# A change to a kernel

A Trainium2 kernel in raw Bass. Each change is traced through the code before it is run; then its result is given, and at the end why.

## The inputs

From the reference program:

~~~python
kernel_name = 'mk_decoder_postln_d1_seqx_r8_4ce92a'
~~~

The reference program's inputs, by name, type and shape:

~~~text
x: float32 [16, 64, 256]
ctx_512: float32 [16, 64, 64]
L0_attn_slope_rate: float32 [16, 1, 1]
L0_attn_w_qkv: float32 [256, 6144]
L0_attn_w_gate: float32 [256, 2048]
L0_attn_w_out: float32 [2048, 256]
L0_attn_rms_weight: float32 [2048]
L0_xattn_Wc: float32 [256, 256]
L0_xattn_bc: float32 [256]
L0_ffn_Wg: float32 [8, 256]
L0_ffn_w1: float32 [8, 704, 256]
L0_ffn_w3: float32 [8, 704, 256]
L0_ffn_w2: float32 [8, 256, 704]
~~~

## The kernel

This version passes the check below. Parts that the changes do not touch are left out, as marked.

~~~python
from contextlib import ExitStack
import concourse.bass as bass
import concourse.mybir as mybir
from concourse.alu_op_type import AluOpType as ALU
ACT = mybir.ActivationFunctionType
F32 = mybir.dt.float32
F32R = mybir.dt.float32r
I32 = mybir.dt.int32
U32 = mybir.dt.uint32
AX_X = mybir.AxisListType.X
P = 128
BATCHES, SEQ, HID = 16, 64, 256
T = BATCHES * SEQ
KT = HID // P
TT = T // P
H, D = 16, 128
# ... lines 17 to 23 left out
VW = 2 * HD + 2
ROWS = 32
NR = P // ROWS
E, INTER = 8, 704
ITILES = -(-INTER // P)
HB = INTER // 2
# ... lines 30 to 36 left out
HPAD = ITILES * P
MIN_TILES = 2 * T // P
MAX_TILES = MIN_TILES + E - 1
# ... lines 40 to 42 left out
def decoder_layer(nc, d):
    with ExitStack() as ctx:
# ... lines 45 to 48 left out
        def sem(name):
            return ctx.enter_context(nc.semaphore(name))
# ... lines 51 to 54 left out
        ones = sb("ones", [P, P])
        before = sb("before", [P, P])
# ... lines 57 to 75 left out
        z2 = [sb(f"z2_{i}", [P, HID]) for i in range(2)]
        xo = sb("xo", [P, HID])
        x2 = sb("x2", [P, TT, HID])
        st2 = sb("st2", [P, TT, 6])
        mv2 = sb("mv2", [P, TT, 2])
# ... lines 81 to 83 left out
        wc = sb("wc", [P, KT, HID])
# ... lines 85 to 89 left out
        rs2 = sb("rs2", [P, TT])
# ... lines 91 to 95 left out
        base = sb("base", [P, E])
        best_at = sb("best_at", [P, TT, E], U32)
        chosen = sb("chosen", [P, TT, 2])
        pick = sb("pick", [P, TT, 2, E])
        sofar = sb("sofar", [P, TT + 1, 2, E])
        slot_f = sb("slot_f", [P, TT, 2])
        far = sb("far", [P, E])
        hop_of = sb("hop_of", [P, TT, 2])
        pos_of = sb("pos_of", [P, TT, 2, E])
        slot_of = sb("slot_of", [P, TT, 2], U32)
        slot = [sb(f"slot{i}", [P, TT], U32) for i in range(2)]
        lower = sb("lower", [P, TT])
        upper = sb("upper", [P, TT])
        ratio = sb("ratio", [P, TT])
        w_best = [sb(f"w_best{i}", [P, TT]) for i in range(2)]
        w_part = sb("w_part", [P, 4, TT])
        weight = [sb(f"weight{i}", [P, TT]) for i in range(2)]
        counts = sb("counts", [P, E])
        more = sb("more", [P, E, TT])
        tiles_of = sb("tiles_of", [P, E])
# ... lines 116 to 131 left out
        steps = sb("steps", [P, 2], I32)
# ... lines 133 to 173 left out
        hid = sb("hid", [P, HPAD])
# ... lines 175 to 183 left out
        sc_all = ctx.enter_context(nc.psum_tensor("ps_qkgv", [P, NR, 512], F32))
        ps_q, ps_k, ps_g, ps_v = (sc_all[:, r, :] for r in range(NR))
        ps_s, ps_o, ps_y0, ps_y1 = (psum(n) for n in ("ps_s", "ps_o", "ps_y0", "ps_y1"))
# ... lines 187 to 218 left out
        s_kz, s_vz = sem("k_zeroed"), sem("v_zeroed")
        s_kl, s_cl, s_wl = sem("k_loaded"), sem("ctx_loaded"), sem("cross_weights_loaded")
        s_va = sem("v_arranged")
        s_pms, s_ms, s_rms = sem("squares_summed"), sem("mean_square"), sem("rms_ready")
        s_z1, s_b1, s_m1, s_e1, s_r1 = sem("z1"), sem("bn1"), sem("mv1"), sem("eps_and_root1"), sem("off1_ready")
        s_x1, s_x1b = sem("x1_ready"), sem("x1_plus_bias")
        s_z2, s_b2, s_m2, s_e2, s_r2 = sem("z2"), sem("bn2"), sem("mv2"), sem("eps_and_root2"), sem("off2_ready")
        s_x2 = sem("x2_ready")
        s_x1t, s_x1T = sem("x1_turned"), sem("x1T_ready")
        s_sc, s_mx, s_sub, s_pe = sem("cross_scores"), sem("row_max"), sem("max_off"), sem("exp_done")
        s_pr = sem("sum_inverse")
        s_pt, s_pT = [sem(f"prob_turned{i}") for i in range(2)], [sem(f"probT_ready{i}") for i in range(2)]
        s_pvx, s_xo = sem("cross_values"), sem("xo_ready")
        s_xot, s_xoT, s_wcd = sem("xo_turned"), sem("xoT_ready"), sem("wc_done")
        s_x2t, s_x2T, s_rt = sem("x2_turned"), sem("x2T_ready"), sem("router_done")
        s_sort, s_at, s_ch, s_pk2 = sem("logits_sorted"), sem("places_found"), sem("choice_numbers"), sem("choice_made")
        s_both, s_cnt, s_pos = sem("choices_added"), sem("rows_counted"), sem("slot_found")
        s_slots, s_scat, s_ordered = sem("slots_ready"), sem("rows_scattered"), sem("slots_ordered")
        s_tot, s_r, s_w = sem("totals_counted"), sem("table_step"), sem("weight_step")
        s_dif, s_rexp = sem("logit_difference"), sem("ratio_ready")
        s_seen = sem("stores_seen")
        s_row, s_tab = sem("row_table"), sem("tile_tables")
# ... lines 241 to 252 left out
        s_yd, s_yr = sem("one_and_outputs_done"), sem("y_copied")
# ... lines 254 to 257 left out
        ps_sc = [sc_all[:, r, :] for r in range(NR)]
        ps_pt = [ps_s, ps_o]
        ps_x1, ps_x = ps_y0, ps_y1
        block = ctx.enter_context(nc.Block())
# ... lines 262 to 270 stand in the diff
            stage(2, 0, True, True, True)
            with eng.Fori(3, last, 2) as i:
                stage(i, 1, True, True, True)
                stage(i + 1, 0, True, True, True)
            stage(last, 1, True, True, True)
            with eng.If(even > 0):
                stage(last + 1, 0, True, True, True)
                stage(last + 2, 1, True, False, True)
                stage(last + 3, 0, False, False, True)
            with eng.Else():
                stage(last + 1, 0, True, False, True)
                stage(last + 2, 1, False, False, True)
        def later(i, n):
            return i >= n if isinstance(i, int) else n <= 3
        def one(t, i):
            return t[0:1, i:i + 1] if isinstance(i, int) else t[0:1, bass.ds(i, 1)]
        @block.sync
        def _(sp):
# ... lines 289 to 304 left out
            def fill_x(i):
                share = x_sorted.rearrange("(c p t) n -> c p t n", c=PAIRS, p=P)
                sp.dma_start(share[i, :, :, :],
                             zero[:, None, :].to_broadcast([P, E * TT // PAIRS, HID])).then_inc(s_xz, 16)
            def fill_y(t0, t1):
                sp.dma_start(y_sorted.rearrange("(t p) n -> p t n", p=P)[:, t0:t1, :],
                             zero[:, None, :].to_broadcast([P, t1 - t0, HID])).then_inc(s_yz, 16)
            def cross_loads(n):
                if n == 6:
                    sp.dma_start(k_all[:, :, :, :].rearrange("p b f n -> p b (f n)"),
                                 zero[:, None, :].to_broadcast([P, BATCHES, 2 * P])).then_inc(s_kz, 16)
# ... lines 316 to 334 left out
                if n == 17:
                    sp.dma_start(wc[:, :, :], d["wcT"].rearrange("(k p) n -> p k n", p=P)).then_inc(s_wl, 16)
                    sp.dma_start(wg[:, :, :], d["wgT"].rearrange("(k p) n -> p k n", p=P)).then_inc(s_wl, 16)
                    sp.dma_start(bc[:, :], d["bc"].to_broadcast([P, HID])).then_inc(s_wl, 16)
# ... lines 339 to 379 left out
            sp.dma_start(acc[:, :, :], zero[:, None, :].to_broadcast([P, TT, HID])).then_inc(s_zero, 16)
# ... lines 381 to 384 left out
            def load_expert(e):
                for w, of in ((w_h, wf_hi), (w_l, wf_lo)):
                    for c in range(4):
                        cols = slice(c * PART, (c + 1) * PART)
                        sp.dma_start(w[:, e % SLOTS, cols].bitcast(F32),
                                     of[:, e * WF + c * PART:e * WF + (c + 1) * PART]).then_inc(s_ew, 16)
# ... lines 391 to 400 left out
            for e in range(SLOTS, E):
                free = sp.value_load(free_at[0:1, e - SLOTS:e - SLOTS + 1], min_val=1, max_val=MAX_TILES + 1)
                sp.wait_ge(s_yd, free)
# ... lines 404 to 410 left out
        def _(act):
            act.dma_start(slope[:, :], d["slope"].to_broadcast([P, H])).then_inc(s_slope, 16)
            act.wait_ge(s_arg, 1)
            nc.scalar.activation(decay[:, :, :], decay[:, :, :], ACT.Exp, scale=-1.0).then_inc(s_exp, 1)
# ... lines 415 to 429 left out
            def step(it, s, first):
# ... lines 431 to 449 left out
                nc.scalar.activation(tg[par][:, :], ps_g[:, :], ACT.Tanh, scale=0.5).then_inc(s_g, 1)
# ... lines 451 to 469 left out
            for hh in range(2):
                rows = slice(hh * SEQ, (hh + 1) * SEQ)
# ... lines 472 to 474 left out
            def exponentials(q, f):
                act.wait_ge(s_sub, 2 * q + f + 1)
                heads = prob[q % 2][:, f * XH // 2:(f + 1) * XH // 2, :]
                ins = nc.scalar.activation(heads, heads, ACT.Exp)
                if f == 1:
                    ins.then_inc(s_pe, 1)
# ... lines 481 to 486 left out
            for p in CROSS_STEPS:
                if has(p + 1):
                    prob_copy(p + 1, 0)
                if has(p):
# ... lines 491 to 493 left out
                    nc.scalar.activation(xoT[:, :, :].rearrange("p k t -> p (k t)"),
                                         ps_x[:, 0:HID], ACT.Copy).then_inc(s_xoT, 1)
                if has(p + 1):
                    prob_copy(p + 1, 1)
                if has(p + 3):
                    q = p + 3
# ... lines 500 to 506 stand in the diff
                                         scale=rs2[:, q:q + 1]).then_inc(s_x2, 1)
                if has(p + 2):
                    for f in range(2):
                        exponentials(p + 2, f)
                if has(p + 3):
# ... lines 512 to 514 left out
                    nc.scalar.activation(x1T[(p + 3) % 2][:, :, :].rearrange("p k t -> p (k t)"),
                                         ps_o[:, 0:HID], ACT.Copy, scale=HD ** -0.5).then_inc(s_x1T, 1)
                if has(p - 1):
                    act.wait_ge(s_x2t, p)
                    if p >= 2:
                        act.wait_ge(s_rt, p - 1)
                    nc.scalar.activation(x2T[:, :, :].rearrange("p k t -> p (k t)"),
# ... lines 522 to 527 stand in the diff
                return act.value_load(one(row, i), min_val=0, max_val=E * T - P)
            first_rows = [row_at(i) for i in range(2)]
            act.wait_ge(s_scat, 2 * TT * 16)
            for i in range(2):
                load_tile(first_rows[i], i)
            act.wait_ge(s_dif, 1)
            nc.scalar.activation(ratio[:, :], ratio[:, :], ACT.Exp).then_inc(s_rexp, 1)
            def expert_stage(i, par, h, t, y):
# ... lines 536 to 548 left out
                if t:
# ... lines 550 to 552 left out
                    nc.scalar.activation(xt_h[nxt][:, :, :].rearrange("p k t -> p (k t)"), ps_x1[:, 0:HID], ACT.Copy
# ... lines 554 to 557 left out
                if h:
                    act.wait_ge(s_ht, i + 1)
                    if later(i, 2):
                        act.wait_ge(s_yd, i)
                    nc.scalar.activation(hidT_h[par][:, 0:4, :].rearrange("p k t -> p (k t)"), ps_s[:, :], ACT.Copy
# ... lines 563 to 569 stand in the diff
                           allow_small_or_imprecise_dtypes=True).then_inc(s_dist, 1)
            nc.gpsimd.memset(visible[:, :], 1.0).then_inc(s_vis, 1)
            pool.wait_ge(s_vis, 1)
            nc.gpsimd.affine_select(out=visible[:, :], in_=visible[:, :], compare_op=ALU.is_ge, fill=0.0,
                                    base=0, pattern=[[1, P]], channel_multiplier=-1).then_inc(s_vis, 1)
# ... lines 575 to 578 left out
            nc.gpsimd.tensor_tensor(dist[:, :], dist[:, :], visible[:, :], ALU.mult).then_inc(s_dist, 1)
            nc.gpsimd.memset(zero[:, :], 0.0).then_inc(s_zt, 1)
            nc.gpsimd.iota(numbers[:, :], pattern=[[1, TABLE]], base=0, channel_multiplier=0,
                           allow_small_or_imprecise_dtypes=True).then_inc(s_rc, 1)
            nc.gpsimd.iota(base[:, :], pattern=[[T, E]], base=0, channel_multiplier=0,
                           allow_small_or_imprecise_dtypes=True).then_inc(s_rc, 1)
            nc.gpsimd.memset(sofar[:, 0, 1, :], 0.0).then_inc(s_rc, 1)
            nc.gpsimd.iota(sofar[:, 0, 0, :], pattern=[[T // P, E]], base=0, channel_multiplier=0,
                           allow_small_or_imprecise_dtypes=True).then_inc(s_rc, 1)
            nc.gpsimd.memset(ident[:, :], 0.0).then_inc(s_cm, 1)
            nc.gpsimd.memset(ones[:, :], 1.0).then_inc(s_cm, 1)
# ... lines 590 to 592 left out
            nc.gpsimd.affine_select(out=ident[:, :], in_=ident[:, :], compare_op=ALU.not_equal, fill=1.0,
                                    base=0, pattern=[[-1, P]], channel_multiplier=1).then_inc(s_const, 1)
            nc.gpsimd.affine_select(out=before[:, :], in_=ones[:, :], compare_op=ALU.is_gt, fill=0.0,
                                    base=0, pattern=[[1, P]], channel_multiplier=-1).then_inc(s_const, 1)
            def add_squares(n, s):
# ... lines 598 to 604 left out
                nc.gpsimd.tensor_tensor(half, half, o_sq[s % 2][:, :], ALU.add).then_inc(s_sqa, 1)
# ... lines 606 to 615 left out
            def inv_root(out, var, eps_ready, done, count, eps):
                if eps is not None:
                    nc.gpsimd.tensor_tensor(var, var, eps, ALU.add).then_inc(eps_ready, 1)
# ... lines 619 to 625 left out
            def scatter(q):
                pool.wait_ge(s_pos, 2 * q + 2)
                nc.gpsimd.tensor_copy(slot_of[:, q, :], slot_f[:, q, :]).then_inc(s_slots, 1)
                pool.wait_ge(s_slots, q + 1)
                if q == 0:
                    pool.wait_ge(s_xz, 16 * PAIRS)
                for k in range(2):
                    pool.indirect_dma_start(
                        out=x_sorted, out_offset=bass.IndirectOffsetOnAxis(ap=slot_of[:, q, k:k + 1], axis=0),
# ... lines 635 to 640 stand in the diff
            for p in CROSS_STEPS:
                if has(p + 3):
                    q = p + 3
                    pool.wait_ge(s_x1, q + 1)
                    nc.gpsimd.tensor_tensor(acc[:, q, :], x_rows[:, q, :], bc[:, :], ALU.add).then_inc(s_x1b, 1)
                if has(p - 3) and p < TT:
                    scatter(p - 3)
                if has(p + 4):
                    pool.wait_ge(s_m1, p + 5)
                    root_and_offset(p + 4, mv1, rs1, off1, s_e1, s_r1)
                if has(p):
                    pool.wait_ge(s_m2, p + 1)
                    root_and_offset(p, mv2, rs2, off2, s_e2, s_r2)
                if has(p - 3) and p >= TT:
                    scatter(p - 3)
            def gather(k, t):
                pool.indirect_dma_start(out=y_got[k][:, t, :], out_offset=None, in_=y_sorted,
                                        in_offset=bass.IndirectOffsetOnAxis(ap=slot[k][:, t:t + 1], axis=0)
                                        ).then_inc(s_ga[t], 16)
            def stored(counts, nth):
                n = [pool.value_load(counts[0:1, par:par + 1], min_val=0, max_val=16 * MAX_TILES)
# ... lines 662 to 664 left out
                nc.gpsimd.tensor_tensor(seen[:, nth - 1:nth], ones[:, 0:1], ones[:, 0:1], ALU.add).then_inc(s_seen, 1)
                pool.wait_ge(s_seen, nth)
            pool.wait_ge(s_tab, 1)
            nc.gpsimd.tensor_tensor(seen[:, 0:1], ones[:, 0:1], ones[:, 0:1], ALU.add).then_inc(s_seen, 1)
            pool.wait_ge(s_ordered, 1)
# ... lines 670 to 681 left out
        def _(dve):
# ... lines 683 to 685 left out
            nc.vector.tensor_tensor(decay[:, :, :], dist[:, None, :].to_broadcast([P, H, P]),
                                    slope[:, :, None].to_broadcast([P, H, P]), ALU.mult).then_inc(s_arg, 1)
            def split_x(c, base):
# ... lines 689 to 691 left out
                dve.wait_ge(s_hi, base)
                nc.vector.tensor_tensor(xl[:, :, toks], x_raw[:, :, toks], xh[:, :, toks],
                                        ALU.subtract).then_inc(s_xs[c], 1)
            def split_a(i, a, base):
                dve.wait_ge(s_wa[a], 16 * i + 16)
                nc.vector.tensor_copy(wa_h[a][:, :, :, :], wa_raw[a][:, :, :, :]).then_inc(s_hi, 1)
                dve.wait_ge(s_hi, base)
                nc.vector.tensor_tensor(wa_l[a][:, :, :, :], wa_raw[a][:, :, :, :], wa_h[a][:, :, :, :],
                                        ALU.subtract).then_inc(s_wasp[a], 1)
            def split_v(i, base):
# ... lines 702 to 704 left out
                dve.wait_ge(s_hi, base)
                nc.vector.tensor_tensor(wv_l[:, :, :], raw, wv_h[:, :, :], ALU.subtract).then_inc(s_wvsp, 1)
            split_x(0, 1)
            dve.wait_ge(s_ah, 1)
            nc.vector.tensor_tensor(wa_l[0][:, :, :, :], wa_raw[0][:, :, :, :], wa_h[0][:, :, :, :],
                                    ALU.subtract).then_inc(s_wasp[0], 1)
            dve.wait_ge(s_ah, 2)
            nc.vector.tensor_tensor(wv_l[:, :, :], wv_raw[:, :, :, :].rearrange("p k a e -> p k (a e)"),
                                    wv_h[:, :, :], ALU.subtract).then_inc(s_wvsp, 1)
            split_x(1, 2)
            dve.wait_ge(s_exp, 1)
            nc.vector.tensor_tensor(decay[:, :, :], decay[:, :, :],
                                    visible[:, None, :].to_broadcast([P, H, P]), ALU.mult).then_inc(s_decay, 1)
            dve.wait_ge(s_small, 16)
            nc.vector.tensor_scalar(rms_w[:, :], rms_w[:, :], 0.5, None, ALU.mult).then_inc(s_half, 1)
            dve.wait_ge(s_half, 1)
            def mask(m, s, it_of, early):
# ... lines 722 to 729 left out
                nc.vector.tensor_tensor(pT[s % 2][:, :].rearrange("p (j i) -> p j i", j=TH),
                                        ps_s[:, :].rearrange("p (j i) -> p j i", j=TH),
                                        head.to_broadcast([P, TH, P]), ALU.mult).then_inc(s_p, 1)
# ... lines 733 to 738 left out
            def low(m, s):
# ... lines 740 to 742 left out
                nc.vector.tensor_tensor(go_l[a][:, toks], go[s % 2][:, :], go_h[a][:, toks],
                                        ALU.subtract).then_inc(s_gl, 1)
            def add_out(i, c):
                for b in range(2):
                    dve.wait_ge(s_y[b], 2 * i + c + 1)
                    part = acc[:, TH * c + 2 * b:TH * c + 2 * b + 2, :].rearrange("p t n -> p (t n)")
                    nc.vector.tensor_tensor(part, part, ps_y[b][:, :], ALU.add).then_inc(s_ya[b], 1)
# ... lines 750 to 768 left out
            def chunk_low(it, s):
# ... lines 770 to 774 left out
                nc.vector.tensor_tensor(wf_l[par][:, :], wf_raw[par][:, :], wf_h[par][:, :],
                                        ALU.subtract).then_inc(s_wfl, 1)
            def scale_out(it):
                dve.wait_ge(s_wo, 16 * it + 16)
                for a in range(2):
                    r = rms_w[:, 2 * it + a:2 * it + a + 1] if isinstance(it, int) \
                        else rms_w[:, bass.ds(2 * it + a, 1)]
                    nc.vector.tensor_scalar(wo_h[:, a, :], wo_raw[:, a, :], r, None, ALU.mult).then_inc(s_woh, 1)
                for a in range(2):
# ... lines 784 to 786 left out
                    ins = nc.vector.scalar_tensor_tensor(out=wo_l[:, a, :], in0=wo_raw[:, a, :], scalar=r,
                                                         in1=wo_h[:, a, :], op0=ALU.mult, op1=ALU.subtract)
                ins.then_inc(s_wosp, 1)
# ... lines 790 to 815 left out
            nc.vector.tensor_scalar(ms[:, :], ps_q[:, 0:TT], 1.0 / (H * D), EPS_RMS, ALU.mult, ALU.add
# ... lines 817 to 820 left out
            dve.wait_ge(s_rms, 1)
            for b in range(2):
                dve.wait_ge(s_ya[b], 2 * PAIRS)
# ... lines 824 to 829 stand in the diff
                    got = ps_x[:, 0:XH // 2 * VW].rearrange("p (j c) -> p j c", c=VW)
                    if p >= 1:
                        dve.wait_ge(s_xo, p)
# ... lines 833 to 835 left out
                    nc.vector.reciprocal(prec[:, :].rearrange("p (j h) -> p j h", h=2), got[:, :, 2 * HD:VW]
                                         ).then_inc(s_pr, 1)
                    dve.wait_ge(s_pr, p + 1)
                    if p >= 1:
                        dve.wait_ge(s_xot, p)
                    tt(xo[:, :].rearrange("p (j h d) -> p j h d", h=2, d=HD),
# ... lines 842 to 854 stand in the diff
                    if q >= 1:
                        dve.wait_ge(s_sub, 2 * q)
                    tred(pmax[:, :].rearrange("p (r c) -> p r c", r=NR),
                         sc_all[:, :, 0:2 * P].rearrange("p r (c t) -> p r c t", t=SEQ), AX_X, ALU.max
# ... lines 859 to 862 left out
                    for f in range(2):
                        tt(prob[q % 2][:, 8 * f:8 * f + 8, :].rearrange("p (r h) t -> p r h t", r=NR),
                           sc_all[:, :, f * P:(f + 1) * P].rearrange("p r (h t) -> p r h t", h=2),
                           pmax[:, :].rearrange("p (r f h) -> p r f h", r=NR, f=2)[:, :, f, :, None]
                           .to_broadcast([P, NR, 2, SEQ]), ALU.subtract).then_inc(s_sub, 1)
                if has(p + 4):
# ... lines 869 to 871 left out
                    nc.vector.scalar_tensor_tensor(out=acc[:, q, :], in0=acc[:, q, :], scalar=rms_r[:, q:q + 1],
                                                   in1=x_rows[:, q, :], op0=ALU.mult, op1=ALU.add).then_inc(s_z1, 1)
# ... lines 874 to 877 left out
                if has(p - 2):
                    q = p - 2
                    dve.wait_ge(s_rt, q + 1)
                    nc.vector.max(best[:, q, :], ps_x1[:, 0:E]).then_inc(s_sort, 1)
                    dve.wait_ge(s_sort, q + 1)
                    nc.vector.max_index(best_at[:, q, :], best[:, q, :], ps_x1[:, 0:E]).then_inc(s_at, 1)
                    dve.wait_ge(s_at, q + 1)
                    tt(pick[:, q, :, :], numbers[:, None, 0:E].to_broadcast([P, 2, E]),
# ... lines 886 to 891 stand in the diff
                    if p >= 2:
                        dve.wait_ge(s_x2, p - 1)
                    tt(z2[p % 2][:, :], ps_x[:, 0:HID], acc[:, p, :], ALU.add).then_inc(s_z2, 1)
                    dve.wait_ge(s_z2, p + 1)
# ... lines 896 to 901 stand in the diff
                ins.then_inc(s_r, 1)
                dve.wait_ge(s_r, made[0])
            ts1 = nc.vector.tensor_scalar
            NT = TABLE
            dve.wait_ge(s_tot, 1)
            table_step(tt(counts[:, :], ps_s[:, 0:E], base[:, :], ALU.subtract))
            table_step(ts1(counts[:, :], counts[:, :], 1.0 / P, None, ALU.mult))
            table_step(tt(more[:, :, :], counts[:, :, None].to_broadcast([P, E, TT]),
                          numbers[:, None, 0:TT].to_broadcast([P, E, TT]), ALU.is_gt))
            table_step(tred(tiles_of[:, :], more[:, :, :], AX_X, ALU.add))
            src = tiles_of
            for i, hop in enumerate((1, 2, 4)):
                dst = run[i % 2]
                nc.vector.tensor_copy(dst[:, 0:hop], src[:, 0:hop])
                table_step(tt(dst[:, hop:], src[:, hop:], src[:, 0:E - hop], ALU.add))
                src = dst
            end = src
            table_step(tt(past[:, :, :], end[:, None, 0:E - 1].to_broadcast([P, NT, E - 1]),
                          numbers[:, :, None].to_broadcast([P, NT, E - 1]), ALU.is_le))
            table_step(ts1(skip[:, :], tiles_of[:, 0:E - 1], -float(P), float(T), ALU.mult, ALU.add))
            table_step(tt(skips[:, :, :], past[:, :, :], skip[:, None, :].to_broadcast([P, NT, E - 1]), ALU.mult))
            table_step(tred(row_f[:, :], skips[:, :, :], AX_X, ALU.add))
            table_step(nc.vector.scalar_tensor_tensor(out=row_f[:, :], in0=numbers[:, :], scalar=float(P),
                                                      in1=row_f[:, :], op0=ALU.mult, op1=ALU.add))
            ts1(row[:, :], row_f[:, :], float(E * T - P), None, ALU.min)
            table_step(ts1(halves_of[:, 0, :], numbers[:, 0:MIN_TILES], 2.0, end[:, E - 1:E], ALU.mult, ALU.is_lt))
            table_step(tred(pairs_f[:, 0:1], halves_of[:, 0, :], AX_X, ALU.add))
            ts1(steps[:, 0:1], pairs_f[:, 0:1], 2.0, -6.0, ALU.mult, ALU.add)
            table_step(nc.vector.scalar_tensor_tensor(out=parity_f[:, :], in0=pairs_f[:, 0:1], scalar=-2.0,
                                                      in1=end[:, E - 1:E], op0=ALU.mult, op1=ALU.add))
            ts1(steps[:, 1:2], parity_f[:, :], 1.0, None, ALU.add).then_inc(s_row, 1)
            table_step(tred(expert[:, :], past[:, :, :], AX_X, ALU.add))
            ts1(wrap[:, :], expert[:, :], 2.0 * SLOTS, -float(SLOTS), ALU.is_ge, ALU.mult)
            table_step(ts1(wrap2[:, :], expert[:, :], float(SLOTS), -float(SLOTS), ALU.is_ge, ALU.mult))
            table_step(tt(wrap[:, :], wrap[:, :], wrap2[:, :], ALU.add))
            tt(place[:, :], expert[:, :], wrap[:, :], ALU.add)
            ts1(need[:, :], expert[:, :], 128.0, 128.0, ALU.mult, ALU.add)
            table_step(ts1(halves_of[:, 1, :], numbers[:, 0:MIN_TILES], 2.0, end[:, E - 2:E - 1],
                           ALU.mult, ALU.is_lt))
            table_step(tred(pairs_f[:, 1:2], halves_of[:, 1, :], AX_X, ALU.add))
            ts1(stores_lo[:, 0:1], pairs_f[:, 1:2], 16.0, None, ALU.mult)
            tt(w_part[:, 0, 0:1], end[:, E - 2:E - 1], pairs_f[:, 1:2], ALU.subtract)
            table_step(tt(w_part[:, 1, 0:1], end[:, E - 1:E], pairs_f[:, 0:1], ALU.subtract))
            ts1(stores_lo[:, 1:2], w_part[:, 0, 0:1], 16.0, None, ALU.mult)
# ... lines 946 to 983 stand in the diff
                        dve.wait_ge(s_si[c], i + 1)
                        if later(i, 1):
                            dve.wait_ge(s_ht, i)
                        tt(hid[:, c * HB:(c + 1) * HB], act_h[:, c * HB:(c + 1) * HB],
                           sc_all[:, 2 * c + 1, 0:HB], ALU.mult).then_inc(s_hm[c], 1)
                if t:
                    dve.wait_ge(s_tH, i + 2)
                    tt(xt_l[1 - par][:, :, :].rearrange("p k t -> p (k t)"), ps_x1[:, 0:HID],
                       xt_h[1 - par][:, :, :].rearrange("p k t -> p (k t)"), ALU.subtract).then_inc(s_tT, 1)
                if y:
                    dve.wait_ge(s_yd, i + 1)
                    if later(i, 3):
                        dve.wait_ge(s_yst[1 - par], 8 * (i - 1) if par else 8 * (i - 2))
                    nc.vector.tensor_copy(y_rows[1 - par][:, :], ps_x[:, 0:HID]).then_inc(s_yr, 1)
                if h:
                    for b, (bank, ks) in enumerate(((ps_s, slice(0, 4)), (ps_o, slice(4, 6)))):
# ... lines 1000 to 1006 stand in the diff
                                               in1=x2[:, t, :], op0=ALU.mult, op1=ALU.add).then_inc(s_c1, 1)
            for t in range(TT):
                dve.wait_ge(s_ga[t], 32)
                dve.wait_ge(s_c1, t + 1)
                nc.vector.scalar_tensor_tensor(out=acc[:, t, :], in0=y_got[1][:, t, :], scalar=weight[1][:, t:t + 1],
                                               in1=acc[:, t, :], op0=ALU.mult, op1=ALU.add).then_inc(s_c2, 1)
# ... lines 1013 to 1016 left out
            for half in range(2):
                dve.wait_ge(s_r3, half + 1)
                for u in range(half * TT // 2, (half + 1) * TT // 2):
                    ts1(acc[:, u, :], acc[:, u, :], mv3[:, u, 0:1], rs3[:, u:u + 1],
                        ALU.subtract, ALU.mult).then_inc(s_x3, 1)
        @block.tensor
        def _(pe):
            mm = nc.tensor.matmul
            def keep_busy(n, out, by, moving):
                for _ in range(n):
                    mm(out, by, moving, start=True, stop=True)
            def project(bank, a, which, c, done, first=False):
# ... lines 1029 to 1032 left out
                for i, (w, x, k) in enumerate(passes):
# ... lines 1034 to 1041 left out
                    ins = mm(bank[:, :], w[:, k, which, :], x[:, k, toks],
                             start=(i == 0), stop=(i == len(passes) - 1))
                ins.then_inc(done, 1)
            def values(n_v, c, part):
# ... lines 1046 to 1048 left out
                for j in range(2):
                    t0 = c * HALF + (2 * part + j) * P
                    for i, (x, w, k) in enumerate(passes):
                        ins = mm(ps_v[:, 2 * j * D:2 * (j + 1) * D], x[:, k, t0:t0 + P], w[:, k, :],
                                 start=(i == 0), stop=(i == len(passes) - 1))
                ins.then_inc(s_pv, 1)
            def scores(m, par):
# ... lines 1056 to 1060 left out
                for j in range(TH):
                    for b in range(per):
                        n = P // per
                        t = slice(j * P + b * n, j * P + (b + 1) * n)
                        ins = mm(ps_s[b * n:(b + 1) * n, t], kT[par][:, t], qT[par][:, t], start=True, stop=True)
                ins.then_inc(s_s, 1)
            def attend(m, s, it_of):
# ... lines 1068 to 1072 left out
                for j in range(TH):
                    t = slice(j * P, (j + 1) * P)
                    ins = mm(ps_o[:, t], v_sb[c][:, j, a, :], pT[s % 2][:, t], start=True, stop=True)
                ins.then_inc(s_o, 1)
            def out_product(i, c):
                pe.wait_ge(s_gl, 4 * i + 3 + c)
                pe.wait_ge(s_wosp, i + 1)
                for b in range(2):
                    if not (isinstance(i, int) and i == 0 and c == 0):
                        pe.wait_ge(s_ya[b], 2 * i + c)
                    for t in range(2):
# ... lines 1084 to 1086 left out
                        for n, (g, w, a) in enumerate(passes):
                            ins = mm(ps_y[b][:, t * HID:(t + 1) * HID], g[:, t0:t0 + P], w[:, a, :],
                                     start=(n == 0), stop=(n == len(passes) - 1))
                    ins.then_inc(s_y[b], 1)
# ... lines 1091 to 1130 left out
            keep_busy(6, ps_q[:, 0:HID], ones[:, :], wc[:, 0, :])
            pe.wait_ge(s_sqa, STEPS)
            for t in range(TT):
                ins = mm(ps_q[:, t:t + 1], sq_acc[:, t * P:(t + 1) * P], ones[:, 0:1], start=True, stop=True)
            ins.then_inc(s_pms, 1)
            out_product(PAIRS - 1, 1)
            pe.wait_ge(s_sq, STEPS)
            pe.wait_ge(s_ya[0], 2 * PAIRS)
            keep_busy(4, ps_s[:, 0:HID], ones[:, :], wc[:, 0, :])
            def turn(bank, src, done, n=KT):
# ... lines 1141 to 1146 stand in the diff
                        pe.wait_ge(s_ya[1], 2 * PAIRS)
                    keep_busy(3, ps_x[:, 0:HID], ones[:, :], wc[:, 0, :])
                if has(p):
                    if p >= 1 and has(p + 2):
                        pe.wait_ge(s_sub, 2 * (p + 2))
                        keep_busy(2, ps_sc[0][:, 2 * P:4 * P], ones[:, :], wc[:, 0, :])
                    if p >= 1:
                        pe.wait_ge(s_z2, p)
# ... lines 1155 to 1158 left out
                    for j in range(XH // 2):
                        f, r = j // NR, j % NR
                        for b in range(2):
                            ins = mm(ps_x[b * SEQ:(b + 1) * SEQ, j * VW:(j + 1) * VW],
                                     probT[f][:, r, b * SEQ:(b + 1) * SEQ],
                                     v_all[:, 2 * p + b, 2 * f + r // 2, :], start=True, stop=True)
                    ins.then_inc(s_pvx, 1)
                if has(p + 2):
# ... lines 1167 to 1172 left out
                    for f in range(2):
                        for b in range(2):
                            for r in range(NR):
                                rows = slice(r * ROWS, (r + 1) * ROWS)
                                cols = slice(b * SEQ, (b + 1) * SEQ)
# ... lines 1178 to 1197 stand in the diff
                    pe.wait_ge(s_x1T, min(q + 2, TT))
                    if p >= 2:
                        pe.wait_ge(s_x2T, p - 1)
                    for b in range(2):
                        turn(ps_pt[b], lambda j: prob[q % 2][:, 8 * b + 2 * j:8 * b + 2 * j + 2, :]
                             .rearrange("p h t -> p (h t)"), s_pt[b], 4)
                if has(p):
                    pe.wait_ge(s_xo, p + 1)
                    turn(ps_x, lambda k: xo[:, k * P:(k + 1) * P], s_xot)
                    if not has(p + 2):
                        keep_busy(1, ps_sc[0][:, 2 * P:4 * P], ones[:, :], wc[:, 0, :])
                if has(p - 2):
                    q = p - 2
# ... lines 1211 to 1221 stand in the diff
                        ins = mm(ps_x[:, 0:HID], xoT[:, k, :], wc[:, k, :], start=(k == 0), stop=(k == KT - 1))
                    ins.then_inc(s_wcd, 1)
                if has(p + 3):
                    q = p + 3
                    pe.wait_ge(s_x1, q + 1)
                    if has(p + 1):
                        pe.wait_ge(s_pT[1], p + 2)
                    elif q >= 1:
                        pe.wait_ge(s_x1T, q)
                    turn(ps_o, lambda k: x_rows[:, q, k * P:(k + 1) * P], s_x1t)
# ... lines 1232 to 1239 stand in the diff
                    else:
                        pe.wait_ge(s_pT[0], TT)
                        if q >= 1:
                            pe.wait_ge(s_x2T, q)
# ... lines 1244 to 1249 stand in the diff
            first_weights = weights_of(0)
            def expert_stage(i, par, h, t, y):
                nxt = 1 - par
                if h:
# ... lines 1254 to 1256 left out
                    for c in range(2):
                        if later(i, 1):
                            pe.wait_ge(s_hm[c], i)
                        for g in range(2):
                            passes = [(x, w, k) for x, w in ((xt_h, w_l), (xt_l, w_h), (xt_h, w_h)) for k in range(KT)]
                            for n, (x, w, k) in enumerate(passes):
                                col = k * 2 * INTER + g * INTER + c * HB
                                ins = mm(sc_all[:, 2 * c + g, 0:HB], x[par][:, k, :],
                                         w[:, bass.ds(at, 1), col:col + HB].rearrange("p a n -> p (a n)"),
                                         start=(n == 0), stop=(n == len(passes) - 1))
                        ins.then_inc(s_h[c], 1)
# ... lines 1268 to 1272 left out
                if y:
# ... lines 1274 to 1280 left out
                    for n, (x, w, k) in enumerate(passes):
                        col = W13 + k * HID
                        ins = mm(ps_x[:, 0:HID], x[nxt][:, k, :],
                                 w[:, bass.ds(at1, 1), col:col + HID].rearrange("p a n -> p (a n)"),
                                 start=(n == 0), stop=(n == len(passes) - 1))
                    ins.then_inc(s_yd, 1)
                if h:
# ... lines 1288 to 1290 left out
                        for b in range(2):
                            pe.wait_ge(s_hT[b], i)
                    for k in range(ITILES):
                        bank, col = (ps_s, k) if k < 4 else (ps_o, k - 4)
# ... lines 1295 to 1301 stand in the diff
    from concourse.bass_utils import run_bass_kernel_spmd
    f = {k: np.ascontiguousarray(v) for k, v in inputs.items()}
    x = f["x"].reshape(T, HID)
    wqkv = f["L0_attn_w_qkv"].reshape(KT, P, 3, H, D)
    wgate = f["L0_attn_w_gate"].reshape(KT, P, 1, H, D)
    wqkg = np.concatenate([wqkv[:, :, 0:2], wgate], axis=2)
    arrays = {
# ... lines 1309 to 1318 left out
        "wf": np.concatenate([
            np.stack([f["L0_ffn_w1"], f["L0_ffn_w3"]], 1).reshape(E, 2 * INTER, KT, P).transpose(0, 3, 2, 1)
# ... lines 1321 to 1338 left out
~~~

## The check

Each version is built for the chip and then run in the instruction-level simulator with its race detector on. The run must end, and the outputs must be finite and agree with the reference within bounds. A version can fail by a data race, a semaphore race, a deadlock, NaN or inf, wrong values, a read of memory that it has not written, or a refusal by the build. The simulator fills memory that was never written with NaN and refuses most reads of bytes that still belong to an earlier tile.

## Change 1, to the kernel above

~~~diff
--- before.py
+++ after.py
@@ -262,9 +262,11 @@
         CROSS_STEPS = range(-4, TT + 3)
         def has(p):
             return 0 <= p < TT
-        def expert_steps(eng, stage):
-            last = eng.value_load(steps[0:1, 0:1], min_val=MIN_TILES - 6, max_val=MAX_TILES - 5) + 3
-            even = eng.value_load(steps[0:1, 1:2], min_val=0, max_val=1)
+        def step_counts(eng):
+            return (eng.value_load(steps[0:1, 0:1], min_val=MIN_TILES - 6, max_val=MAX_TILES - 5) + 3,
+                    eng.value_load(steps[0:1, 1:2], min_val=0, max_val=1))
+        def expert_steps(eng, stage, counts):
+            last, even = counts
             stage(-1, 1, False, True, False)
             stage(0, 0, True, True, False)
             stage(1, 1, True, True, True)
@@ -500,7 +502,7 @@
                     act.wait_ge(s_r1, q + 1)
                     nc.scalar.activation(x_rows[:, q, :], acc[:, q, :], ACT.Identity, bias=off1[:, q:q + 1],
                                          scale=rs1[:, q:q + 1]).then_inc(s_x1, 1)
-                if has(p - 1):
+                if has(p - 1) and p < TT:
                     q = p - 1
                     act.wait_ge(s_r2, q + 1)
                     nc.scalar.activation(x2[:, q, :], z2[q % 2][:, :], ACT.Identity, bias=off2[:, q:q + 1],
@@ -522,6 +524,7 @@
                                          ps_s[:, 0:HID], ACT.Copy).then_inc(s_x2T, 1)
             act.wait_ge(s_yz, 48)
             act.wait_ge(s_row, 1)
+            bounds = step_counts(act)
             def load_tile(r, par):
                 act.dma_start(xt_rows[par][:, :], x_sorted[bass.ds(r, P), :]).then_inc(s_xt[par], 16)
             def row_at(i):
@@ -563,7 +566,7 @@
                                          ).then_inc(s_hTh[0], 1)
                     nc.scalar.activation(hidT_h[par][:, 4:6, :].rearrange("p k t -> p (k t)"), ps_o[:, 0:2 * P],
                                          ACT.Copy).then_inc(s_hTh[1], 1)
-            expert_steps(act, expert_stage)
+            expert_steps(act, expert_stage, bounds)
         @block.gpsimd
         def _(pool):
             nc.gpsimd.iota(dist[:, :], pattern=[[1, P]], base=0, channel_multiplier=-1,
@@ -635,6 +638,8 @@
                         in_=x2[:, q, :], in_offset=None).then_inc(s_scat, 16)
             def root_and_offset(q, mv, rs, off, eps_and_root, done):
                 inv_root(rs[:, q:q + 1], mv[:, q, 1:2], eps_and_root, eps_and_root, 2 * q + 1, eps_ln[:, :])
+                if rs is rs2 and q == TT - 1:
+                    return
                 pool.wait_ge(eps_and_root, 2 * q + 2)
                 nc.gpsimd.tensor_scalar(off[:, q:q + 1], mv[:, q, 0:1], rs[:, q:q + 1], -1.0, ALU.mult, ALU.mult
                                         ).then_inc(done, 1)
@@ -824,6 +829,13 @@
             dve.wait_ge(s_sth[0], 16 * (CHUNKS // 2))
             dve.wait_ge(s_stl[0], 16 * (CHUNKS // 2))
             tt, tred = nc.vector.tensor_tensor, nc.vector.tensor_reduce
+            def slots_of(q):
+                bank = ps_x1 if q < TT - 3 else ps_x
+                dve.wait_ge(s_cnt, q + 1)
+                for k in range(2):
+                    nc.vector.tensor_tensor_reduce(out=pos_of[:, q, k, :], in0=bank[:, E:2 * E],
+                                                   in1=pick[:, q, k, :], scale=1.0, scalar=0.0, op0=ALU.mult,
+                                                   op1=ALU.add, accum_out=slot_f[:, q, k:k + 1]).then_inc(s_pos, 1)
             for p in CROSS_STEPS:
                 if has(p):
                     dve.wait_ge(s_pvx, p + 1)
@@ -842,13 +854,8 @@
                        got[:, :, 0:2 * HD].rearrange("p j (h d) -> p j h d", h=2),
                        prec[:, :].rearrange("p (j h) -> p j h", h=2)[:, :, :, None]
                        .to_broadcast([P, XH // 2, 2, HD]), ALU.mult).then_inc(s_xo, 1)
-                if has(p - 3):
-                    q = p - 3
-                    dve.wait_ge(s_cnt, q + 1)
-                    for k in range(2):
-                        nc.vector.tensor_tensor_reduce(out=pos_of[:, q, k, :], in0=ps_x1[:, E:2 * E],
-                                                       in1=pick[:, q, k, :], scale=1.0, scalar=0.0, op0=ALU.mult,
-                                                       op1=ALU.add, accum_out=slot_f[:, q, k:k + 1]).then_inc(s_pos, 1)
+                if has(p - 3) and has(p):
+                    slots_of(p - 3)
                 if has(p + 2):
                     q = p + 2
                     dve.wait_ge(s_sc, q + 1)
@@ -886,6 +893,8 @@
                        best_at[:, q, 0:2, None].to_broadcast([P, 2, E]), ALU.is_equal).then_inc(s_pk2, 1)
                     dve.wait_ge(s_pk2, q + 1)
                     tt(sofar[:, q + 1, :, :], sofar[:, q, :, :], pick[:, q, :, :], ALU.add).then_inc(s_both, 1)
+                if has(p - 3) and not has(p):
+                    slots_of(p - 3)
                 if has(p):
                     dve.wait_ge(s_wcd, p + 1)
                     dve.wait_ge(s_x1b, p + 1)
@@ -896,6 +905,10 @@
                     nc.vector.bn_stats(st2[:, p, :], z2[p % 2][:, :]).then_inc(s_b2, 1)
                     dve.wait_ge(s_b2, p + 1)
                     nc.vector.bn_aggr(mv2[:, p, :], st2[:, p, :]).then_inc(s_m2, 1)
+                if p == TT - 1:
+                    dve.wait_ge(s_e2, 2 * TT)
+                    nc.vector.tensor_scalar(x2[:, p, :], z2[p % 2][:, :], mv2[:, p, 0:1], rs2[:, p:p + 1],
+                                            ALU.subtract, ALU.mult).then_inc(s_x2, 1)
             made = [0]
             def table_step(ins):
                 made[0] += 1
@@ -946,38 +959,42 @@
             ts1(stores_all[:, 0:1], pairs_f[:, 0:1], 16.0, None, ALU.mult)
             ts1(stores_all[:, 1:2], w_part[:, 1, 0:1], 16.0, None, ALU.mult)
             ts1(free_at[:, :], end[:, :], 1.0, None, ALU.add).then_inc(s_tab, 1)
-            dve.wait_ge(s_pos, 2 * TT)
-            table_step(tt(far[:, :], end[:, :], tiles_of[:, :], ALU.subtract))
-            table_step(nc.vector.scalar_tensor_tensor(out=far[:, :], in0=far[:, :], scalar=float(P), in1=base[:, :],
-                                                      op0=ALU.mult, op1=ALU.subtract))
-            table_step(tt(pos_of[:, :, :, :], pick[:, :, :, :],
-                          far[:, None, None, :].to_broadcast([P, TT, 2, E]), ALU.mult))
-            table_step(tred(hop_of[:, :, :], pos_of[:, :, :, :], AX_X, ALU.add))
-            table_step(tt(hop_of[:, :, :], slot_f[:, :, :], hop_of[:, :, :], ALU.add))
-            tt(slot[0][:, :], hop_of[:, :, 0], hop_of[:, :, 1], ALU.min)
-            tt(slot[1][:, :], hop_of[:, :, 0], hop_of[:, :, 1], ALU.max).then_inc(s_ordered, 1)
-            steps_w = [0]
-            def weight_step(ins):
-                steps_w[0] += 1
-                ins.then_inc(s_w, 1)
-                dve.wait_ge(s_w, steps_w[0])
             tt(ratio[:, :], best[:, :, 1], best[:, :, 0], ALU.subtract).then_inc(s_dif, 1)
-            nc.vector.tensor_copy(chosen[:, :, :], best_at[:, :, 0:2]).then_inc(s_ch, 1)
+            dve.wait_ge(s_row, 1)
+            bounds = step_counts(dve)
+            def order_and_weights():
+                dve.wait_ge(s_pos, 2 * TT)
+                table_step(tt(far[:, :], end[:, :], tiles_of[:, :], ALU.subtract))
+                table_step(nc.vector.scalar_tensor_tensor(out=far[:, :], in0=far[:, :], scalar=float(P), in1=base[:, :],
+                                                          op0=ALU.mult, op1=ALU.subtract))
+                table_step(tt(pos_of[:, :, :, :], pick[:, :, :, :],
+                              far[:, None, None, :].to_broadcast([P, TT, 2, E]), ALU.mult))
+                table_step(tred(hop_of[:, :, :], pos_of[:, :, :, :], AX_X, ALU.add))
+                table_step(tt(hop_of[:, :, :], slot_f[:, :, :], hop_of[:, :, :], ALU.add))
+                tt(slot[0][:, :], hop_of[:, :, 0], hop_of[:, :, 1], ALU.min)
+                tt(slot[1][:, :], hop_of[:, :, 0], hop_of[:, :, 1], ALU.max).then_inc(s_ordered, 1)
+                steps_w = [0]
+                def weight_step(ins):
+                    steps_w[0] += 1
+                    ins.then_inc(s_w, 1)
+                    dve.wait_ge(s_w, steps_w[0])
+                nc.vector.tensor_copy(chosen[:, :, :], best_at[:, :, 0:2]).then_inc(s_ch, 1)
+                dve.wait_ge(s_ch, 2)
+                tt(lower[:, :], chosen[:, :, 0], chosen[:, :, 1], ALU.is_lt)
+                tt(upper[:, :], chosen[:, :, 0], chosen[:, :, 1], ALU.is_gt)
+                dve.wait_ge(s_rexp, 1)
+                weight_step(ts1(w_best[0][:, :], ratio[:, :], 1.0, None, ALU.add))
+                weight_step(nc.vector.reciprocal(w_best[0][:, :], w_best[0][:, :]))
+                weight_step(tt(w_best[1][:, :], w_best[0][:, :], ratio[:, :], ALU.mult))
+                tt(w_part[:, 0, :], w_best[0][:, :], lower[:, :], ALU.mult)
+                tt(w_part[:, 1, :], w_best[1][:, :], upper[:, :], ALU.mult)
+                tt(w_part[:, 2, :], w_best[0][:, :], upper[:, :], ALU.mult)
+                weight_step(tt(w_part[:, 3, :], w_best[1][:, :], lower[:, :], ALU.mult))
+                tt(weight[0][:, :], w_part[:, 0, :], w_part[:, 1, :], ALU.add)
+                weight_step(tt(weight[1][:, :], w_part[:, 2, :], w_part[:, 3, :], ALU.add))
+            nc.vector.memset(counts[:, :], 0.0).then_inc(s_yd, 1)
+            nc.vector.memset(hid[:, INTER:HPAD], 0.0).then_inc(s_ch, 1)
             dve.wait_ge(s_ch, 1)
-            tt(lower[:, :], chosen[:, :, 0], chosen[:, :, 1], ALU.is_lt)
-            tt(upper[:, :], chosen[:, :, 0], chosen[:, :, 1], ALU.is_gt)
-            dve.wait_ge(s_rexp, 1)
-            weight_step(ts1(w_best[0][:, :], ratio[:, :], 1.0, None, ALU.add))
-            weight_step(nc.vector.reciprocal(w_best[0][:, :], w_best[0][:, :]))
-            weight_step(tt(w_best[1][:, :], w_best[0][:, :], ratio[:, :], ALU.mult))
-            tt(w_part[:, 0, :], w_best[0][:, :], lower[:, :], ALU.mult)
-            tt(w_part[:, 1, :], w_best[1][:, :], upper[:, :], ALU.mult)
-            tt(w_part[:, 2, :], w_best[0][:, :], upper[:, :], ALU.mult)
-            weight_step(tt(w_part[:, 3, :], w_best[1][:, :], lower[:, :], ALU.mult))
-            tt(weight[0][:, :], w_part[:, 0, :], w_part[:, 1, :], ALU.add)
-            weight_step(tt(weight[1][:, :], w_part[:, 2, :], w_part[:, 3, :], ALU.add))
-            nc.vector.memset(counts[:, :], 0.0).then_inc(s_yd, 1)
-            weight_step(nc.vector.memset(hid[:, INTER:HPAD], 0.0))
             def expert_stage(i, par, h, t, y):
                 if h:
                     for c in range(2):
@@ -1000,7 +1017,9 @@
                         dve.wait_ge(s_hTh[b], i + 1)
                         tt(hidT_l[par][:, ks, :].rearrange("p k t -> p (k t)"), bank[:, 0:(ks.stop - ks.start) * P],
                            hidT_h[par][:, ks, :].rearrange("p k t -> p (k t)"), ALU.subtract).then_inc(s_hT[b], 1)
-            expert_steps(dve, expert_stage)
+                if isinstance(i, int) and i == 1:
+                    order_and_weights()
+            expert_steps(dve, expert_stage, bounds)
             for t in range(TT):
                 dve.wait_ge(s_ga[t], 16)
                 nc.vector.scalar_tensor_tensor(out=acc[:, t, :], in0=y_got[0][:, t, :], scalar=weight[0][:, t:t + 1],
@@ -1141,6 +1160,23 @@
                 for k in range(n):
                     ins = nc.tensor.transpose(bank[:, k * P:(k + 1) * P], src(k), ident[:, :])
                 ins.then_inc(done, 1)
+            def counts_of(q):
+                bank = ps_x1 if q < TT - 3 else ps_x
+                pe.wait_ge(s_both, q + 1)
+                if q < TT - 3:
+                    pe.wait_ge(s_at, q + 1)
+                else:
+                    pe.wait_ge(s_pos, 2 * q)
+                if q == TT - 1:
+                    pe.wait_ge(s_x2T, TT)
+                    for k in range(2):
+                        ins = mm(ps_s[:, 0:E], ones[:, :], sofar[:, TT, k, :], start=(k == 0), stop=(k == 1))
+                    ins.then_inc(s_tot, 1)
+                for n, (of, rows) in enumerate(((ones, sofar), (before, pick))):
+                    for k in range(2):
+                        ins = mm(bank[:, E:2 * E], of[:, :], rows[:, q, k, :], start=(n == 0 and k == 0),
+                                 stop=(n == 1 and k == 1))
+                ins.then_inc(s_cnt, 1)
             for p in CROSS_STEPS:
                 if p < 0:
                     if p == CROSS_STEPS[0]:
@@ -1178,20 +1214,8 @@
                                 ins = mm(ps_sc[r][cols, f * P:(f + 1) * P], x1T[q % 2][rows, f, cols],
                                          k_all[rows, 2 * q + b, f, :], start=True, stop=True)
                     ins.then_inc(s_sc, 1)
-                if has(p - 3):
-                    q = p - 3
-                    pe.wait_ge(s_both, q + 1)
-                    pe.wait_ge(s_at, min(q + 1, TT))
-                    if q == TT - 1:
-                        pe.wait_ge(s_x2T, TT)
-                        for k in range(2):
-                            ins = mm(ps_s[:, 0:E], ones[:, :], sofar[:, TT, k, :], start=(k == 0), stop=(k == 1))
-                        ins.then_inc(s_tot, 1)
-                    for n, (of, rows) in enumerate(((ones, sofar), (before, pick))):
-                        for k in range(2):
-                            ins = mm(ps_x1[:, E:2 * E], of[:, :], rows[:, q, k, :], start=(n == 0 and k == 0),
-                                     stop=(n == 1 and k == 1))
-                    ins.then_inc(s_cnt, 1)
+                if has(p - 3) and has(p):
+                    counts_of(p - 3)
                 if has(p + 1):
                     q = p + 1
                     pe.wait_ge(s_pe, q + 1)
@@ -1211,11 +1235,14 @@
                     pe.wait_ge(s_x2T, q + 1)
                     if q >= 1:
                         pe.wait_ge(s_at, q)
-                    if q >= 1:
-                        pe.wait_ge(s_pos, 2 * q)
+                        pe.wait_ge(s_pos, 2 * min(q, TT - 3))
                     for k in range(KT):
                         ins = mm(ps_x1[:, 0:E], x2T[:, k, :], wg[:, k, :], start=(k == 0), stop=(k == KT - 1))
                     ins.then_inc(s_rt, 1)
+                if has(p - 3) and not has(p):
+                    if p == TT:
+                        pe.wait_ge(s_z2, TT)
+                    counts_of(p - 3)
                 if has(p):
                     pe.wait_ge(s_xoT, p + 1)
                     for k in range(KT):
@@ -1232,8 +1259,7 @@
                 if has(p - 1):
                     q = p - 1
                     if not has(p):
-                        pe.wait_ge(s_z2, TT)
-                        keep_busy(8, ps_x[:, 0:HID], ones[:, :], wc[:, 0, :])
+                        keep_busy(2, ps_x[:, 0:HID], ones[:, :], wc[:, 0, :])
                     pe.wait_ge(s_x2, q + 1)
                     if has(p + 1):
                         pe.wait_ge(s_pT[0], p + 2)
@@ -1244,6 +1270,7 @@
                     turn(ps_s, lambda k: x2[:, q, k * P:(k + 1) * P], s_x2t)
             keep_busy(14, ps_o[:, 0:HID], ones[:, :], wc[:, 0, :])
             pe.wait_ge(s_tab, 1)
+            bounds = step_counts(pe)
             def weights_of(i):
                 return (pe.value_load(one(need, i), min_val=128, max_val=128 * E),
                         pe.value_load(one(place, i), min_val=0, max_val=SLOTS - 1))
@@ -1295,7 +1322,7 @@
                         ins = nc.tensor.transpose(bank[:, col * P:(col + 1) * P], hid[:, k * P:(k + 1) * P],
                                                   ident[:, :])
                     ins.then_inc(s_ht, 1)
-            expert_steps(pe, expert_stage)
+            expert_steps(pe, expert_stage, bounds)
 def kernel(**inputs):
     import numpy as np
     import concourse.bacc as bacc
~~~

### Trace

1. The hunks, in order. With T=1024 and P=128, TT=8, so `CROSS_STEPS` is -4..10.
   - `step_counts` splits two `value_load`s of `steps` out of `expert_steps`.
   - ACT: the x2 step runs only for p<TT, so q=0..6.
   - ACT, PE and DVE load `bounds` early and pass them in.
   - Pool: `root_and_offset` returns early for rs2 with q=7, so `s_r2` ends at 7.
   - DVE: `slots_of(q)` reads `ps_x1` for q<5 and `ps_x` for q=5,6,7. It runs early for p<=7, and after the top-two block for p=8..10.
   - DVE at p=7 makes x2[:,7] itself, with `s_e2` and `s_x2`.
   - DVE: the slot ordering and weights move into `order_and_weights`, called after expert stage 1. The `hid` memset now signals `s_ch`.
   - PE: `counts_of(q)` has the same bank choice and runs later for p=8..10. The router's `s_pos` wait is capped at 10.
   - PE: the `s_z2` wait at p=8 moves up before `counts_of`, and `keep_busy(8, ps_x...)` becomes `keep_busy(2, ps_x...)`.

2. Early loads. ACT loads after `act.wait_ge(s_row, 1)`. DVE loads after its own added `dve.wait_ge(s_row, 1)`. PE loads after `s_tab`, which DVE raises after the instruction carrying `s_row`. Both columns of `steps` are written ahead of or by the `s_row` instruction. The first column is followed by a `table_step` wait on a later DVE instruction. On PE that order is further covered by the later `table_step` waits before `s_tab`. Nothing wrong appears here.

3. The last x2. Pool raises `s_e2` twice per q, as its count argument `2 * q + 1` and wait `2 * q + 2` show, so `dve.wait_ge(s_e2, 2 * TT)` = 16 covers rs2[:,7]. The early return drops only off2[:,7], whose reader (ACT at p=8) is gone. Mean and rs2 are [P,1] scalars of one dtype (F32, the `sb` default as used), legal on VectorE. z2[1] holds p=7. (z - mean)*rs equals the former scale and offset form.

4. Who raises `s_x2`? ACT raises it for q=0..6 and DVE for q=7. PE at p=7 asks `pe.wait_ge(s_x2, q + 1)` = 7. Is ACT's seventh increment ordered before DVE's? At p=7 ACT issues the xoT copy, then x2[:,6]. DVE's x2[:,7] needs `s_wcd` 8, which needs `s_xoT` 8, and then `s_e2` 16. Its own wait on x2 is only `s_x2` >= 6. Router q=5 gives `s_x2T` 6, from ACT's p=6. None of the printed waits reaches ACT's x2[:,6], so 6 from ACT plus 1 from DVE could satisfy PE's 7. In normal timing ACT comes long before, since `s_r2` 7 is raised by Pool ahead of its q=7 root. This is a possible semaphore race, dependent on schedule.

5. The counts for q=0..4 run at p=3..7 in `ps_x1[:, 8:16]`, with `s_at` q+1. DVE reads them after `s_cnt`. The router for q=5 waits `s_pos` 10 in `2 * min(q, 5)`, so slots 0..4 are read before its `start=True` clears the bank's bits. For q=6 and 7 the cap stays 10, right because later counts no longer sit in `ps_x1`. `s_at` q covers the previous top-two reads.

6. The counts for q=5 run at p=8. PE's order there: router q=6; `pe.wait_ge(s_z2, TT)` = 8, so DVE has finished reading `ps_x[:, 0:HID]` for z2 of p=7; then `counts_of(5)` with `s_both` 6 and `s_pos` 10. Its four matmuls write `ps_x[:, 8:16]`, and the last raises `s_cnt` to 6. The entry to the bank is closed by `s_z2`.

7. What does PE issue next at p=8? `has(p)` and `has(p + 3)` are false. `has(p - 1)` holds with q=7, and `if not has(p):` leads straight to

   `keep_busy(2, ps_x[:, 0:HID], ones[:, :], wc[:, 0, :])`.

   Each of its matmuls has `start=True` and writes columns 0..255 of `ps_x`, which include 8..15. Is there a wait for DVE to have read the counts? The wait that stood here was `s_z2`, now ahead of `counts_of` and concerned with z2 only. The next wait, `s_x2` 8, follows `keep_busy`. So none exists between the `s_cnt` matmul and the overwrite.

8. DVE's side at p=8: first the `has(p - 2)` block for q=6, with `max`, `max_index`, `pick` and `sofar` and their waits. Only then `slots_of(5)`, which waits `s_cnt` 6 and reads `ps_x[:, 8:16]` twice through `in0=bank[:, E:2 * E]`. PE needs none of this before `keep_busy`. The filler matmuls and the two DVE reads touch the same bytes of one bank with no order between them. The PSUM page of the Trainium skill says a TensorE write and a VectorE read of one bank and quadrant at once raise a collision, and that nothing arbitrates. On the likely timing the filler lands first, and `slot_f[:, 5, :]` comes from column sums of `wc` rather than from positions. On every schedule the pair is unordered.

9. Could the bank be another one? `ps_x1, ps_x = ps_y0, ps_y1`, and `bank = ps_x1 if q < TT - 3 else ps_x` with q=5 gives `ps_x` in both helpers. `keep_busy` names `ps_x` too. At p=9 and p=10 `has(p - 1)` is false, so q=6 and q=7 meet no filler, and `s_pos` 12 and 14 guard their overwrites. The fault is at p=8 alone.

10. Totals at q=7 (p=10): `s_x2T` 8 orders the write to `ps_s` after ACT's last copy of it, and `s_tot` is raised as before. DVE's later reads stand behind `dve.wait_ge(s_tot, 1)`.

11. The moved block. `order_and_weights` waits `s_pos` 16, long met. `s_dif` was raised earlier and ACT's ratio comes before its expert stages, so `s_rexp` arrives. `s_ch` is 1 for the `hid` memset and 2 for `chosen`, both on DVE, and the wait for 1 sits before the copy is issued. Pool waits `s_ordered` before the slots are used; DVE reaches it in stage 1 without needing gathers. `s_yd` still gets its first one from DVE's memset before the stages. No cycle shows in these lines.

12. Weighing. The `s_x2` counting in step 4 is a fault possible on some orders. The filler of step 7 against the slot reads of step 8 is unordered on every run, on the same bytes of PSUM, and normally destroys the counts as well. Wrong slots would follow, but the race detector is expected to report the unordered access first. The forecast is a data race on `ps_x` at p=8, with a semaphore race on `s_x2` as the next candidate.

Verdict before the run: it fails with a data race (chance of passing: 5 in 100).

### Result

The version failed with a semaphore race.

~~~text
SemaphoreRace: DVE (I-2206) increments semaphore 173:x2_ready from 7 to 8 and is not ordered after PE (I-3781)'s wait for it >= 7, which can be met by Activation (I-779) (incremented it to 7) and also by this update: on hardware the wait may pass after either.
~~~

## Trying a fix

Step 4 found it: DVE's `x2[:, 7]` raises `s_x2` to 8, unordered after ACT's 7 or PE's `s_x2` >= 7. DVE must wait for ACT's seven. Step 7's `ps_x` filler also needs mending; `ps_sc[0]` is idle then, so PE need not wait for DVE.

~~~diff
--- before.py
+++ after.py
@@ -908,4 +908,5 @@
                 if p == TT - 1:
                     dve.wait_ge(s_e2, 2 * TT)
+                    dve.wait_ge(s_x2, TT - 1)
                     nc.vector.tensor_scalar(x2[:, p, :], z2[p % 2][:, :], mv2[:, p, 0:1], rs2[:, p:p + 1],
                                             ALU.subtract, ALU.mult).then_inc(s_x2, 1)
@@ -1260,5 +1261,5 @@
                     q = p - 1
                     if not has(p):
-                        keep_busy(2, ps_x[:, 0:HID], ones[:, :], wc[:, 0, :])
+                        keep_busy(2, ps_sc[0][:, 2 * P:4 * P], ones[:, :], wc[:, 0, :])
                     pe.wait_ge(s_x2, q + 1)
                     if has(p + 1):
~~~

The wait for 7 puts DVE's increment after all seven of ACT's, the ones that PE's wait counts. ACT's seventh needs `s_r2` 7 from Pool at p=6, not this DVE instruction, so no cycle appears. The filler leaves `ps_x` alone; DVE's last score reads precede `s_pe` 8, which PE waits for at p=6. The main risk is a further fault in the moved slot ordering or in left-out lines. Chance of passing: 85 in 100.

The patched version passed the check.

The run confirms that the two hunks together pass; neither was tested alone, so no run shows the filler's overwrite, and the patched version was not run on a chip. The patch cures the fault. It gives up one overlap: DVE's `x2[:, 7]` may no longer start before ACT's `x2[:, 6]` is done. PE could instead keep the filler in `ps_x` behind `pe.wait_ge(s_pos, 12)`, at the price of a wait for DVE.

## Why change 1 failed

For a wait for at least a count, an increment that it did not count, but that could supply the count in place of one that it counted, is safe only when ordered after the wait, or after the increments that it counted. The message's last clause applies this rule. Before the change ACT alone raised the semaphore, on a queue the Trainium skill calls strict FIFO, so each increment followed the ones before it.

The order is missing on a chip too, and PE could then transpose an unfinished `x2[:, 6, :]`. However, DVE's increment must first come through PE, z2, the statistics and Pool, while `x2[:, 6]` is ACT's next instruction, so actual harm is unclear (not run).

The trace in hindsight. Step 4 found the reported fault, then discounted it as "dependent on schedule". The check lists a semaphore race as a failure of its own, and the message shows that the missing order is enough for it.

Step 12 ranked it second, with "the race detector is expected to report the unordered access first". DVE's program order speaks against that: it issues the `s_x2` increment at p=7, ahead of the `slots_of(5)` reads at p=8 that the data race needs.

The filler fault in steps 7 and 8 still follows from the printed lines, but the failing run stopped without showing it. The patched version does not have it, because its filler writes `ps_sc[0][:, 2 * P:4 * P]`.

To carry over. When one iteration's producer moves to another engine but keeps the shared semaphore, check for each earlier wait whether the new increment can supply its last count. Judge this by the waits and each queue's order, not by the usual timing.
